# A change to a kernel

A Trainium2 kernel in raw Bass. Each change is traced through the code before it is run; then its result is given, and at the end why.

## The inputs

From the reference program:

~~~python
kernel_name = 'mk_gnn_resnorm_d1_gnn_r8_4e3f2a'
~~~

The reference program's inputs, by name, type and shape:

~~~text
x: float32 [1250, 768]
src: int32 [20000]
dst: int32 [20000]
L0_gnn_W1: float32 [768, 2048]
L0_gnn_att_src1: float32 [4, 512]
L0_gnn_att_dst1: float32 [4, 512]
L0_gnn_b1: float32 [2048]
L0_gnn_W2: float32 [2048, 768]
L0_gnn_att_src2: float32 [1, 768]
L0_gnn_att_dst2: float32 [1, 768]
L0_gnn_b2: float32 [768]
~~~

## The kernel

This version passes the check below. Parts that the changes do not touch are left out, as marked.

~~~python
from contextlib import ExitStack
import concourse.bass as bass
from concourse import mybir
F32 = mybir.dt.float32
F32R = mybir.dt.float32r
BF16 = mybir.dt.bfloat16
U16 = mybir.dt.uint16
I32 = mybir.dt.int32
ALU = mybir.AluOpType
ACT = mybir.ActivationFunctionType
AX = mybir.AxisListType
RMAX = bass.bass_isa.ReduceOp.max
N = 1250
E = 20000
B = 125
NB = N // B
PAIRS = E // (2 * B)
D = 768
H = 4
HC = 512
KD = D // 128
# ... lines 22 to 27 stand in the diff
EPS = 1e-5
MASKED = -1.0e30
BANK = 512
BB = 4
CW = BB * B
TCH = [(0, BB), (BB, 2 * BB), (2 * BB, NB)]
# ... lines 34 to 38 left out
def steps(eng, n, front, back, body):
    for j in range(front):
        body(j, j % 2)
    if n - back > front:
        with eng.Fori(front // 2, (n - back) // 2) as k:
            for u in range(2):
# ... lines 45 to 53 stand in the diff
    xT_d = nc.dram_tensor("xT_scratch", (NB, 128, KD * B), F32, kind="Internal").ap()
    hid_d = nc.dram_tensor("hidden_scratch", (N, HID), F32, kind="Internal").ap()
    with ExitStack() as ctx:
        def sem(name):
            return ctx.enter_context(nc.semaphore(name))
        cursor = [((nc.sbuf_base + 31) // 32) * 32]
        top = [cursor[0]]
        def sb(name, shape, dt):
            size = 1
            for s in shape[1:]:
                size *= s
            size *= {F32: 4, F32R: 4, I32: 4, BF16: 2, U16: 2}[dt]
            t = nc.alloc_sbuf_tensor_at(name, shape, dt, offset=cursor[0])
            cursor[0] += ((size + 31) // 32) * 32
            top[0] = max(top[0], cursor[0])
            return t
        C = sb("counts", [B, NB, N], U16)
        ident = sb("ident", [128, 128], F32)
        ident_b = sb("ident_b", [128, 128], BF16)
        colid = sb("colid", [B, N], U16)
# ... lines 74 to 86 left out
        al2 = sb("al2", [B, 2, NB], F32)
# ... lines 88 to 92 left out
        base0 = cursor[0]
        W1hi = sb("W1hi", [128, KD, HC], F32R)
        W1lo = sb("W1lo", [128, KD, HC], F32R)
        w1raw = sb("w1raw", [128, KD, HC], F32)
        hhi = sb("hhi", [B, NB, HC], F32R)
        hlo = sb("hlo", [B, NB, HC], F32R)
        base1 = cursor[0]
        cursor[0] = base1 - 2 * NB * HC * 4
        xall = sb("xall", [B, NB, D], F32)
        cursor[0] = base1
        xahi = sb("xahi", [128, KD, NB, B], F32R)
        xalo = sb("xalo", [128, KD, NB, B], F32R)
        base_attr = cursor[0]
        xt_raw = sb("xt_raw", [128, XR, KD * B], F32)
        cursor[0] = base_attr
        attr = sb("attr", [128, 2 * H, HC], F32)
# ... lines 109 to 111 left out
        junk_w = sb("junk_w", [128, 2, HC], BF16)
# ... lines 113 to 127 left out
        live_late = cursor[0]
        rows = sb("rows", [2 * H, N], F32)
        oh_src = sb("oh_src", [B, SLOTS, N], BF16)
# ... lines 131 to 134 left out
        cursor[0] = base1
        PThi = sb("PThi", [B, 2, NB, B], F32R)
        PTlo = sb("PTlo", [B, 2, NB, B], F32R)
        xr = sb("xr", [128, 2, 2, KD * B], F32R)
# ... lines 139 to 171 stand in the diff
        PS = ctx.enter_context(nc.psum_tensor("ps", [128, 8, BANK], F32))
        ld_edges = sem("ld_edges")
        ld_x = [sem(f"ld_x{i}") for i in range(NB // XL)]
# ... lines 175 to 177 left out
        xT_stored = [sem(f"xT_stored{i}") for i in range(XR)]
        ld_b1 = sem("ld_b1")
        ld_xf = [sem(f"ld_xf{i}") for i in range(2)]
# ... lines 181 to 187 stand in the diff
        consts = sem("consts")
        consts_v = sem("consts_v")
        edges_f = sem("edges_f")
# ... lines 191 to 200 left out
        xr_lo = sem("xr_lo")
# ... lines 202 to 205 left out
        mm_done = sem("mm_done")
# ... lines 207 to 226 left out
        m_done = sem("m_done")
# ... lines 228 to 235 left out
        pt_lo = sem("pt_lo")
        v_done = sem("v_done")
        neg_done = sem("neg_done")
# ... lines 239 to 244 stand in the diff
        ht_lo = sem("ht_lo")
        h2_ps = sem("h2_ps")
        h2_sb = sem("h2_sb")
        al2_done = sem("al2_done")
        bc2_ps = sem("bc2_ps")
        bc2_sb = sem("bc2_sb")
# ... lines 251 to 259 left out
        y_done = sem("y_done")
        def count_bank(s, c):
            return PS[0:B, 2 + 3 * s + c, 0:(TCH[c][1] - TCH[c][0]) * B]
# ... lines 263 to 268 stand in the diff
                    eng.value_load(rng_i[0:1, 2, b:b + 1], min_val=0, max_val=NB * QUADS))
        def at_pair(first, i, v):
            return nc.s_assert_within(first + 2 * i + v, 0, PAIRS - 1,
                                      skip_runtime_bounds_check_because="a block's steps end at the last pair")
# ... lines 273 to 277 left out
        def act_exp(act, g, s, buf):
            act.wait_ge(e_done, g + 1)
            act.wait_ge(m_done, g + 1)
            act.activation(buf[:, s, :], buf[:, s, :], ACT.Exp, scale=SLOPE, bias=expb[:, bass.ds(g, 1)]
                           ).then_inc(p_done, 1)
        def act_split(act, g, s, hi):
            act.wait_ge(t_done, g + 1)
            act.activation(hi[:, s, 0:8, :].rearrange("p (a b) n -> p a (b n)", a=2),
                           PS[0:B, 2:4, 0:4 * B], ACT.Copy)
            act.activation(hi[:, s, 8:10, :].rearrange("p b n -> p (b n)"),
                           PS[0:B, 4, 0:2 * B], ACT.Copy).then_inc(pt_hi, 1)
        def dve_max(dve, g, b, row, scr, dcol):
            dve.tensor_scalar(scr[:], C[:, bass.ds(b, 1), :].rearrange("p o n -> p (o n)"), 0.0, MASKED,
# ... lines 291 to 296 left out
            dve.scalar_tensor_tensor(mneg[:], mx[:], -1.0, dcol, ALU.mult, ALU.subtract).then_inc(m_neg, 1)
            dve.wait_ge(m_neg, g + 1)
            dve.scalar_tensor_tensor(negm[:, bass.ds(g, 1)], mneg[:], SLOPE, mneg[:], ALU.mult, ALU.min
                                     ).then_inc(m_sb, 1)
            dve.wait_ge(m_sb, g + 1)
            dve.scalar_tensor_tensor(expb[:, bass.ds(g, 1)], dcol, SLOPE, negm[:, bass.ds(g, 1)], ALU.mult, ALU.add
                                     ).then_inc(m_done, 1)
        def dve_counts(dve, g, b, s, buf):
            dve.wait_ge(p_done, g + 1)
            dve.scalar_tensor_tensor(buf[:, s, :], buf[:, s, :], 1.0,
                                     C[:, bass.ds(b, 1), :].rearrange("p o n -> p (o n)"),
# ... lines 308 to 311 left out
            dve.reciprocal(rden[:, bass.ds(g, 1)], deps[:]).then_inc(d_done, 1)
        def dve_split(dve, g, s, hi, lo):
            dve.wait_ge(pt_hi, g + 1)
            dve.tensor_tensor(lo[:, s, 0:8, :].rearrange("p (a b) n -> p a (b n)", a=2), PS[0:B, 2:4, 0:4 * B],
                              hi[:, s, 0:8, :].bitcast(F32).rearrange("p (a b) n -> p a (b n)", a=2), ALU.subtract)
            dve.tensor_tensor(lo[:, s, 8:10, :].rearrange("p b n -> p (b n)"), PS[0:B, 4, 0:2 * B],
                              hi[:, s, 8:10, :].bitcast(F32).rearrange("p b n -> p (b n)"), ALU.subtract
                              ).then_inc(pt_lo, 1)
        def pe_transpose(pe, g, s, buf):
            for bank, (lo, hi) in enumerate(TCH):
                for b in range(lo, hi):
                    t = pe.transpose(PS[0:B, 2 + bank, (b - lo) * B:(b - lo + 1) * B],
                                     buf[:, s, b * B:(b + 1) * B], ident[0:B, 0:B])
            t.then_inc(t_done, 1)
        @block.sync
        def _(sp):
# ... lines 328 to 332 left out
            def load_w1(h):
                sp.dma_start(w1raw[:], W1[:, h * HC:(h + 1) * HC].rearrange("(k p) c -> p k c", p=128)
# ... lines 335 to 342 left out
            sp.dma_start(attr[:, 0:H, :], as1.rearrange("(o h) c -> o h c", o=1).broadcast_to([128, H, HC])
                         ).then_inc(ld_att, 16)
            sp.dma_start(attr[:, H:2 * H, :], ad1.rearrange("(o h) c -> o h c", o=1).broadcast_to([128, H, HC])
# ... lines 346 to 348 left out
            for n in range(2 * KD):
                if n >= 3:
                    sp.wait_ge(wa_done, H * (n - 2))
                sp.dma_start(w1raw[:, 2 * (n % 3):2 * (n % 3) + 2, :],
                             W1[128 * (n // 2):128 * (n // 2) + 128, bass.ts(n % 2, 2 * HC)]
# ... lines 354 to 357 left out
            sp.wait_ge(mm_done, NB)
            sp.dma_start(b1row[:], b1.rearrange("(o n) -> o n", o=1).broadcast_to([B, HID])).then_inc(ld_b1, 16)
            def load_xf(h, j, s):
                if not (h == 1 and isinstance(j, int) and j < 2):
                    sp.wait_ge(xr_lo, NB * (h - 1) + j - 1)
                sp.dma_start(xf[:, s, :], xT_d[bass.ds(j, 1), :, :].rearrange("o p n -> p (o n)")).then_inc(ld_xf[s], 16)
# ... lines 364 to 374 stand in the diff
                steps(sp, NB, 0, 2, head)
                if h + 1 < H:
                    with sp.Fori(2, NB // 2) as k:
                        for u in range(2):
                            load_xf(h + 1, 2 * k + u, u)
                if h + 2 < H:
# ... lines 381 to 407 stand in the diff
            sp.wait_ge(al2_done, 2 * NB)
            sp.dma_start(b2row[:], b2.rearrange("(o n) -> o n", o=1).broadcast_to([B, D])).then_inc(ld_b2, 16)
            def load_xres(b, s):
                if not (isinstance(b, int) and b < 2):
                    sp.wait_ge(y_x, b - 1)
                sp.dma_start(xres[:, s, :], x[bass.ds(b * B, B), :]).then_inc(ld_xres[s], 16)
            def store_out(b, s):
                sp.wait_ge(y_done, b + 1)
                sp.dma_start(out[bass.ds(b * B, B), :], y[:, bass.ds(b, 1), :].rearrange("p o n -> p (o n)")
# ... lines 417 to 427 left out
        def _(pool):
            pool.memset(ident[:], 0.0).then_inc(consts, 1)
            pool.iota(colid[:], [[1, N]], base=0, channel_multiplier=0).then_inc(consts, 1)
# ... lines 431 to 441 left out
            pool.affine_select(out=ident[:], in_=ident[:], compare_op=ALU.not_equal, fill=1.0, base=0,
                               pattern=[[-1, 128]], channel_multiplier=1).then_inc(consts, 1)
            pool.wait_ge(plan, 6)
            pool.partition_all_reduce(keyr[:], key[:], PAIRS, RMAX).then_inc(keys_red, 1)
            def split_w1(h, k):
# ... lines 447 to 452 stand in the diff
            for k in range(KD):
                split_w1(0, k)
            for j in range(4):
                pool_add(pool, j, j % 2, prow, arow[:, H - 1, :])
            for h in range(H):
                def step(j, s):
# ... lines 459 to 461 left out
                        pool_add(pool, NB * h + j + 4, s, prow, arow[:, H - 1 - nh, :])
                    if h + 1 < H and not (isinstance(j, int) and j >= KD):
# ... lines 464 to 469 stand in the diff
                        for u in range(2):
                            split_x(h + 1, 2 * k + u, u)
                    pool_add(pool, NB * (h + 1) + 3, 1, prow, arow[:, H - 2 - h, :])
            def pow_var(b, s):
                pool.wait_ge(y_var, b + 1)
                pool.tensor_tensor(rstd[:, bass.ds(b, 1)], vpe[:], mhalf[:], ALU.pow).then_inc(y_pow, 1)
            for j in range(4):
                pool_add(pool, H * NB + j, j % 2, prow2, arow2[:])
            def step2(j, s):
                pow_var(j, s)
                if not isinstance(j, int):
                    pool_add(pool, H * NB + j + 4, s, prow2, arow2[:])
            steps(pool, NB, 0, 4, step2)
        @block.scalar
        def _(act):
            def copy_xT(j):
# ... lines 486 to 490 left out
                act.activation(xt_raw[:, r, 0:4 * B], PS[:, p, 0:4 * B], ACT.Copy)
                act.activation(xt_raw[:, r, 4 * B:KD * B], PS[:, p + 1, 0:2 * B], ACT.Copy).then_inc(xt_raw_done, 1)
            def split_x(h, j, s):
                act.wait_ge(ld_xf[s], 16 * (NB // 2) * (h - 1) + 8 * (j - s) + 16)
                if not (isinstance(j, int) and j < 2):
                    act.wait_ge(mm_done, 2 * NB * h + j - 1)
                act.activation(xr[:, s, 0, :], xf[:, s, :], ACT.Copy).then_inc(xr_hi, 1)
            def split_w1(k):
                act.activation(W1hi[:, bass.ds(k, 1), :], w1raw[:, bass.ds(k, 1), :], ACT.Copy).then_inc(w1_hi, 1)
            def split_h(h, j, s):
                act.wait_ge(mm_done, 2 * NB * h + j + 1)
                act.activation(hhi[:, bass.ds(j, 1), :].rearrange("p o c -> p (o c)"), PS[0:B, s, :], ACT.Copy
                               ).then_inc(h_hi, 1)
            def clear(b):
                if b >= 2:
                    act.wait_ge(c_done, b - 1)
                act.activation(PS[0:B, 2 + 3 * (b % 2):5 + 3 * (b % 2), 0:CW],
                               zero[:].rearrange("p (o n) -> p o n", o=1).broadcast_to([B, 3, CW]), ACT.Copy
                               ).then_inc(zeroed, 1)
            def one_hots(b):
                first, count, before = edge_steps(act, b)
                with act.Fori(0, count) as i:
                    turn = (before + i) % 2
                    for v in range(2):
                        pair = at_pair(first, i, v)
                        half = 2 * (before + i) + v
                        sq_v = oh_sq[:, bass.ds(turn, 1), v, :, :].rearrange("p o u n -> p (o u n)")
                        act.wait_ge(oh_free, 2 * half + 2)
                        for u in range(2):
                            sq = act.activation(sq_v[:, u * B:(u + 1) * B], colid[:, b * B:(b + 1) * B], ACT.Square, scale=-1.0,
                                                bias=ecol[:, u, bass.ds(pair, 1)])
                        sq.then_inc(sq_done, 1)
                        act.wait_ge(sq_done, half + 1)
                        act.activation(oh_dst[:, bass.ds(turn, 1), 2 * v:2 * v + 2, :].rearrange("p o u n -> p (o u n)"),
                                       sq_v, ACT.Relu, scale=-1.0, bias=one[:]).then_inc(ohd_done, 1)
            def counts_out(b):
# ... lines 527 to 529 left out
                act.activation(C[:, b, 0:2 * CW].rearrange("p (a n) -> p a n", a=2),
                               PS[0:B, 2 + 3 * s:4 + 3 * s, 0:CW], ACT.Copy)
                act.activation(C[:, b, 2 * CW:N], count_bank(s, 2), ACT.Copy).then_inc(c_done, 1)
            def row_out(to, set_):
                p = 2 + 3 * set_
                act.activation(to[:, 0:2 * CW].rearrange("p (a n) -> p a n", a=2), PS[0:B, p:p + 2, 0:CW], ACT.Copy)
                return act.activation(to[:, 2 * CW:N], count_bank(set_, 2), ACT.Copy)
# ... lines 537 to 541 left out
            for what, b in PROLOGUE:
                if what == "counts":
# ... lines 544 to 560 left out
                elif what == "fold" and b == 2 * KD - 1:
                    act.wait_ge(wa_done, 2 * H * KD)
                    act.activation(wahi[:], wa_f[:], ACT.Copy).then_inc(wa_hi, 1)
                elif what == "scores":
                    if b == 0:
                        split_h(0, NB - 3, 1)
                    for c in (range(2) if b == 0 else (2,)):
                        act.wait_ge(rows_ps, c + 1)
                        act.activation(rows[:, TCH[c][0] * B:TCH[c][1] * B],
                                       PS[0:2 * H, c % 2, 0:(TCH[c][1] - TCH[c][0]) * B], ACT.Copy).then_inc(rows_sb, 1)
                    if b == 1:
                        act.wait_ge(al_ps, 1)
                        act.activation(al[:], PS[0:B, 1, 0:2 * H * NB].rearrange("p (b v) -> p v b", v=2 * H), ACT.Copy
                                       ).then_inc(al_sb, 1)
                        counts_out(NB - 2)
            def scores(h, b, s):
                act_relu(act, s, prow, arow[:, H - 1 - h, :], al_up[:, h, bass.ds(b, 1)])
            act.wait_ge(al_sb, 1)
            act.activation(al_up[:], al[:, H:2 * H, :], ACT.Copy, scale=UP).then_inc(up_sb, 1)
            act.wait_ge(bc_ps, 1)
            row_out(arow[:, H - 1, :], 0).then_inc(bc_sb, 1)
# ... lines 582 to 590 left out
            for h in range(1, H):
                act.wait_ge(bc_ps, h + 1)
                row_out(arow[:, H - 1 - h, :], h % 2).then_inc(bc_sb, 1)
            act_split(act, 0, 0, PThi)
            scores(0, 2, 0)
# ... lines 596 to 601 stand in the diff
                    more = lambda n: not (h == H - 1 and isinstance(j, int) and j + n >= NB)
                    nxt = lambda n: (h + 1, j + n - NB) if isinstance(j, int) and j + n >= NB else (h, j + n)
# ... lines 604 to 606 left out
                    if more(2) and not last:
                        act.wait_ge(mm_done, 2 * NB * h + NB + j + 1)
                        act_split(act, g + 2, s, PThi)
                    act.wait_ge(v_done, g + 1)
                    if not (isinstance(j, int) and j < 2 and h == 0):
                        act.wait_ge(hid_stored[s], stored(h, j, s))
                    act.activation(ebuf[:, s, :], vbuf[:, s, :], ACT.Relu, scale=-1.0).then_inc(neg_done, 1)
                    act.wait_ge(neg_done, g + 1)
                    act.activation(ebuf[:, s, :], ebuf[:, s, :], ACT.Exp, scale=-1.0).then_inc(ex_done, 1)
                    if h + 1 < H and not (isinstance(j, int) and j >= KD):
# ... lines 617 to 622 stand in the diff
                def stored(h, j, s):
                    return 16 * (NB // 2) * h + 8 * (j - s)
                def split_w1_of(h1, k):
                    if isinstance(k, int) and k == 0:
                        act.wait_ge(ld_w1, 16 * (h1 + 1))
                        act.wait_ge(mm_done, 2 * NB * (h1 - 1) + NB)
                    split_w1(k)
                steps(act, NB, 2, 4, step)
                if h + 1 < H:
                    def make(j, s):
                        if not (isinstance(j, int) and j >= NB - 2):
                            split_x(h + 1, j + 2, s)
                        split_h(h + 1, j, s)
# ... lines 636 to 662 stand in the diff
                act.activation(h2hi[:, bass.ds(b, 1), :], h2f[:, bass.ds(b, 1), :], ACT.Copy).then_inc(h2_hi, 1)
            G2 = H * NB
# ... lines 665 to 680 stand in the diff
                    split_h2(2 * k + u, u)
            scores2(2, 0)
# ... lines 683 to 696 left out
            steps(act, NB, 0, 4, step2)
        @block.vector
        def _(dve):
# ... lines 700 to 716 left out
            dve.tensor_copy(ident_b[:], ident[:]).then_inc(consts_v, 1)
            dve.wait_ge(ecol_ps, 1)
            dve.tensor_copy(ecol[:].rearrange("p a n -> p (a n)"), PS[0:B, 7, 0:4 * PAIRS]).then_inc(ecol_sb, 1)
# ... lines 720 to 723 left out
            dve.tensor_tensor(rng_f[:, 1, :], keyr[0:1, 0:NB], rng_f[:, 3, :], ALU.subtract).then_inc(plan, 1)
# ... lines 725 to 742 left out
            dve.tensor_tensor(rng_f[:, 2, :], rng_f[:, 3, :], rng_f[:, 1, :], ALU.subtract)
# ... lines 744 to 747 left out
            def split_xT(j):
# ... lines 749 to 752 left out
                dve.tensor_tensor(xalo[:, :, j, :], raw, xahi[:, :, j, :].bitcast(F32), ALU.subtract).then_inc(xt_lo, 1)
            def split_h(h, j, s):
                dve.wait_ge(h_hi, NB * h + j + 1)
                dve.tensor_tensor(hlo[:, bass.ds(j, 1), :].rearrange("p o c -> p (o c)"), PS[0:B, s, :],
                                  hhi[:, bass.ds(j, 1), :].bitcast(F32).rearrange("p o c -> p (o c)"),
                                  ALU.subtract).then_inc(h_lo, 1)
            def fold(n):
                k, half = n // 2, n % 2
                dve.wait_ge(ld_wk[n % 3], 16 * (n // 3 + 1))
                for i, v in enumerate((2 * half, H + 2 * half, 2 * half + 1, H + 2 * half + 1)):
# ... lines 763 to 767 left out
            def one_hots(b):
                first, count, before = edge_steps(dve, b)
                with dve.Fori(0, count) as i:
                    for v in range(2):
                        pair = at_pair(first, i, v)
                        dve.wait_ge(oh_free, SLOTS * (before + i) + 2 * v + 2 + DSLOTS - SLOTS)
                        for u in range(2):
                            oh = dve.tensor_scalar(oh_src[:, 2 * v + u, :], colid[:], ecol[:, 2 + u, bass.ds(pair, 1)], None,
# ... lines 776 to 779 left out
            for what, b in PROLOGUE:
                if what == "counts":
# ... lines 782 to 790 left out
                elif what == "fold":
                    fold(b)
                    if b == 2 * KD - 1:
                        dve.wait_ge(wa_hi, 1)
                        dve.tensor_tensor(walo[:], wa_f[:], wahi[:].bitcast(F32), ALU.subtract).then_inc(wa_lo, 1)
            def maxima(h, b):
                dve_max(dve, NB * h + b, b, arow[:, H - 1 - h, :], nbr, al[:, H + h, bass.ds(b, 1)])
# ... lines 798 to 809 left out
            dve_counts(dve, 2, 2, 0, prow)
            dve_split(dve, 1, 1, PThi, PTlo)
# ... lines 812 to 817 stand in the diff
                    more = lambda n: not (h == H - 1 and isinstance(j, int) and j + n >= NB)
                    at = lambda n: j + n - NB if isinstance(j, int) and j + n >= NB else j + n
                    dve.wait_ge(mm_done, 2 * NB * h + NB + j + 1)
                    dve.wait_ge(d_done, g + 1)
                    dve.scalar_tensor_tensor(vbuf[:, s, :], PS[0:B, s, :], rden[:, bass.ds(g, 1)],
                                             b1row[:, h * HC:(h + 1) * HC], ALU.mult, ALU.add).then_inc(v_done, 1)
# ... lines 824 to 827 left out
                    if more(3):
                        dve_counts(dve, g + 3, at(3), 1 - s, prow)
# ... lines 830 to 835 stand in the diff
                steps(dve, NB, 0, 4, step)
                if h + 1 < H:
                    def make(j, s):
                        split_h(h + 1, j, s)
                        if not (isinstance(j, int) and j >= NB - 3):
# ... lines 841 to 859 stand in the diff
                if not (isinstance(b, int) and b == 0):
                    dve.wait_ge(al2_done, 2 * b)
                blk = h2f[:, bass.ds(b, 1), :].rearrange("p o n -> p (o n)")
                for v in range(2):
                    dve.scalar_tensor_tensor(a2junk[:, v, :], blk, 1.0, a2row[:, v, :], ALU.mult, ALU.mult,
                                             accum_out=al2[:, v, bass.ds(b, 1)]).then_inc(al2_done, 1)
            def h2_step(b, s):
                split_hT(2 * b + 2, 0)
                split_hT(2 * b + 3, 1)
                scores2(b, s)
            steps(dve, NB, 2, 2, lambda b, s: h2_step(b, s) if not (isinstance(b, int) and b == NB - 1) else scores2(b, s))
            G2 = H * NB
            def maxima2(b):
                dve_max(dve, G2 + b, b, arow2[:], nbr2, al2[:, 1, bass.ds(b, 1)])
            def split_h2(b, s):
                dve.wait_ge(h2_hi, b + 1)
# ... lines 876 to 887 stand in the diff
                    split_h2(2 * k + u, u)
            maxima2(2)
# ... lines 890 to 893 left out
            def step2(j, s):
                g = G2 + j
                more = lambda n: not (isinstance(j, int) and j + n >= NB)
                yb = y[:, bass.ds(j, 1), :]
                y2 = yb.rearrange("p o (a n) -> p (o a) n", a=2)
                y1 = yb.rearrange("p o n -> p (o n)")
                banks = PS[0:B, 0:2, 0:DH] if s == 0 else PS[0:B, 5:7, 0:DH]
                dve.wait_ge(mm2_done, j + 1)
                dve.wait_ge(d_done, g + 1)
                dve.scalar_tensor_tensor(y2, banks, rden[:, bass.ds(g, 1)],
                                         b2row[:].rearrange("p (a n) -> p a n", a=2), ALU.mult, ALU.add
# ... lines 905 to 916 left out
                for a in range(2):
                    last = dve.bn_stats(bnst[:, a, :], y1[:, a * DH:(a + 1) * DH])
# ... lines 919 to 927 left out
                dve.tensor_scalar(y1, y1, mv[:, 0:1],
                                  rstd[:, bass.ds(j, 1)], ALU.subtract, ALU.mult).then_inc(y_done, 1)
            def xres_loaded(j, s):
                return 8 * (j - s) + 16
            steps(dve, NB, 0, 4, step2)
        @block.tensor
        def _(pe):
            pe.wait_ge(consts, 8)
            pe.wait_ge(edges_f, 2)
            for n in range(4):
                t = pe.transpose(PS[0:B, 7, n * PAIRS:(n + 1) * PAIRS], (dst_f, src_f)[n // 2][:, n % 2, :],
                                 ident[0:PAIRS, 0:PAIRS])
            t.then_inc(ecol_ps, 1)
            def transpose_x(j, s):
# ... lines 942 to 948 left out
                for k in range(KD):
                    t = pe.transpose(PS[:, p + k // 4, (k % 4) * B:(k % 4 + 1) * B],
                                     xall[:, j, k * 128:(k + 1) * 128],
                                     ident[0:B, 0:B])
                t.then_inc(xt_ps, 1)
            def products(dst, parts, start, stop):
                (ahi, alo), (bhi, blo) = parts
                pe.matmul(dst, ahi, bhi, start=start, stop=False)
                pe.matmul(dst, ahi, blo, start=False, stop=False)
                return pe.matmul(dst, alo, bhi, start=False, stop=stop)
            def h_block(j):
# ... lines 960 to 965 left out
                for k in range(KD):
                    t = products(PS[0:B, j % 2, :], ((xahi[:, k, j, :], xalo[:, k, j, :]), (W1hi[:, k, :], W1lo[:, k, :])),
                                 k == 0, k == KD - 1)
                t.then_inc(mm_done, 1)
            def counts(b):
                s = b % 2
                pe.wait_ge(zeroed, b + 1)
                t = pe.matmul(PS[0:B, 2 + 3 * s + b // BB, (b % BB) * B:(b % BB + 1) * B], ident_b[0:B, 0:B],
# ... lines 974 to 977 left out
                with pe.Fori(0, count) as i:
                    turn = (before + i) % 2
                    for v in range(2):
                        pe.wait_ge(oh_done, 2 * (before + i) + v + 1)
                        pe.wait_ge(ohd_done, 2 * (before + i) + v + 1)
                        for slot in (2 * v, 2 * v + 1):
                            for c, (lo, hi) in enumerate(TCH):
                                t = pe.matmul(count_bank(s, c),
                                              oh_dst[:, bass.ds(turn, 1), slot, :].rearrange("p o n -> p (o n)"), oh_src[:, slot, lo * B:hi * B],
                                              start=False, stop=False, skip_group_check=True)
                        t.then_inc(oh_free, 2)
            def score_rows(c):
                lo, hi = TCH[c]
                for k in range(KD):
                    t = products(PS[0:2 * H, c % 2, 0:(hi - lo) * B],
                                 ((wahi[:, k, :], walo[:, k, :]), (xahi[:, k, lo:hi, :].rearrange("p b n -> p (b n)"),
# ... lines 994 to 1001 stand in the diff
            pe.wait_ge(ranges, 1)
            pe.wait_ge(consts_v, 3)
            for what, b in PROLOGUE:
                if what == "counts":
                    counts(b)
# ... lines 1007 to 1018 left out
                elif what == "scores":
# ... lines 1020 to 1022 left out
                    for j in range(NB):
                        t = pe.transpose(PS[0:B, 1, 2 * H * j:2 * H * (j + 1)], rows[:, j * B:(j + 1) * B],
                                         ident[0:2 * H, 0:2 * H])
# ... lines 1026 to 1028 left out
                    spread(lambda b: al[:, 0, b:b + 1], 0).then_inc(bc_ps, 1)
# ... lines 1030 to 1032 left out
            for h in range(1, H):
                if h >= 2:
                    pe.wait_ge(bc_sb, h - 1)
                spread(lambda b: al[:, h, b:b + 1], h % 2).then_inc(bc_ps, 1)
# ... lines 1037 to 1042 stand in the diff
                    if not (h == H - 1 and isinstance(j, int) and j == NB - 1):
                        pe.wait_ge(pc_done, g + 2)
                        pe.wait_ge(pt_lo, g + 1)
                        pe_transpose(pe, g + 1, 1 - s, prow)
                    else:
                        pe.wait_ge(pt_lo, g + 1)
                    if isinstance(j, int) and j < 2:
# ... lines 1050 to 1055 stand in the diff
                    t.then_inc(mm_done, 1)
                steps(pe, NB, 2, 2, step)
                if h + 1 < H:
                    def make(j, s):
                        if isinstance(j, int) and j < 2:
                            pe.wait_ge(w1_lo, KD * (h + 2))
                            pe.wait_ge(v_done, NB * (h + 1) - 1 + j)
                        else:
                            pe.wait_ge(h_lo, NB * (h + 1) + j - 1)
                        pe.wait_ge(xr_lo, NB * h + j + 1)
                        for k in range(KD):
                            t = products(PS[0:B, s, :],
                                         ((xr[:, s, 0, k * B:(k + 1) * B], xr[:, s, 1, k * B:(k + 1) * B]),
# ... lines 1069 to 1112 stand in the diff
            def step2(j, s):
                g = G2 + j
                if not (isinstance(j, int) and j == NB - 1):
# ... lines 1116 to 1122 left out
                for b in range(NB):
                    if isinstance(j, int) and j == 0:
                        pe.wait_ge(h2_lo, b + 1)
                    for a in range(2):
                        t = products(PS[0:B, 5 * s + a, 0:DH],
                                     ((PT2hi[:, s, b, :], PT2lo[:, s, b, :]),
                                      (h2hi[:, b, a * DH:(a + 1) * DH], h2lo[:, b, a * DH:(a + 1) * DH])),
                                     b == 0, b == NB - 1)
                t.then_inc(mm2_done, 1)
            steps(pe, NB, 2, 2, step2)
_INS = ["x", "src", "dst", "L0_gnn_W1", "L0_gnn_att_src1", "L0_gnn_att_dst1", "L0_gnn_b1",
        "L0_gnn_W2", "L0_gnn_att_src2", "L0_gnn_att_dst2", "L0_gnn_b2"]
def kernel(**inputs):
# ... lines 1136 to 1145 left out
    args.append(nc.dram_tensor("out_0", (N, D), F32, kind="ExternalOutput").ap())
# ... lines 1147 to 1149 left out
~~~

## The check

Each version is built for the chip and then run in the instruction-level simulator with its race detector on. The run must end, and the outputs must be finite and agree with the reference within bounds. A version can fail by a data race, a semaphore race, a deadlock, NaN or inf, wrong values, a read of memory that it has not written, or a refusal by the build. The simulator fills memory that was never written with NaN and refuses most reads of bytes that still belong to an earlier tile.

## Change 1, to the kernel above

~~~diff
--- before.py
+++ after.py
@@ -22,6 +22,8 @@
 HID = H * HC
 KC = HID // 128
 KH = KC // 2
+W2E = 6
+WR = 3
 DH = D // 2
 SLOPE = 0.2
 UP = 1 / SLOPE - 1
@@ -45,9 +47,9 @@
                 body(2 * k + u, u)
     for j in range(n - back, n):
         body(j, j % 2)
-PROLOGUE = ([("counts", 0), ("counts", 1), ("x", 0), ("h", 0), ("fold", 0), ("counts", 2), ("h", 1), ("fold", 1), ("fold", 2)]
-            + [("counts", 3), ("h", 2), ("fold", 3), ("fold", 4), ("counts", 4), ("h", 3), ("fold", 5), ("fold", 6)]
-            + [("counts", 5), ("h", 4), ("fold", 7), ("fold", 8), ("counts", 6), ("h", 5), ("fold", 9)]
+PROLOGUE = ([("counts", 0), ("counts", 1), ("x", 0), ("h", 0), ("counts", 2), ("h", 1), ("fold", 0), ("fold", 1)]
+            + [("counts", 3), ("h", 2), ("fold", 2), ("fold", 3), ("counts", 4), ("h", 3), ("fold", 4), ("fold", 5)]
+            + [("counts", 5), ("h", 4), ("fold", 6), ("fold", 7), ("counts", 6), ("h", 5), ("fold", 8), ("fold", 9)]
             + [("counts", 7), ("h", 6), ("fold", 10), ("counts", 8), ("h", 7), ("fold", 11)]
             + [("scores", 0), ("scores", 1), ("counts", 9)])
 def gat_kernel(nc, x, src, dst, W1, as1, ad1, b1, W2, as2, ad2, b2, out):
@@ -139,33 +141,39 @@
         b1row = sb("b1row", [B, HID], F32)
         vbuf = sb("vbuf", [B, 2, HC], F32)
         ebuf = sb("ebuf", [B, 2, HC], F32)
+        arow_at = cursor[0]
         arow = sb("arow", [B, H, N], F32)
         assert cursor[0] - N * 4 >= base1 + 2 * NB * KD * B * 4
         prow = sb("prow", [B, 2, N], F32)
+        heads_last = cursor[0]
         nbr = sb("nbr", [B, N], BF16)
         assert cursor[0] <= live_late
         xf = sb("xf", [128, 2, KD * B], F32)
         cursor[0] = base0
-        W2hi = sb("W2hi", [128, KC, D], F32R)
-        W2lo = sb("W2lo", [128, KC, D], F32R)
+        W2p = sb("W2p", [128, KC, 2, D], F32R)
+        assert base0 + W2E * 2 * D * 4 <= base0 + 3 * KD * HC * 4
         h2f = sb("h2f", [B, NB, D], F32)
-        hThi = sb("hThi", [128, 2, KH, B], F32R)
-        hTlo = sb("hTlo", [128, 2, KH, B], F32R)
+        base2 = cursor[0]
+        cursor[0] = (arow_at + N * 4 + 31) // 32 * 32
+        assert base2 <= cursor[0] and cursor[0] + 2 * KH * B * 4 <= arow_at + H * N * 4
+        hT = sb("hT", [128, 2, 2, KH, B], F32R)
+        a2row = sb("a2row", [B, 2, D], F32)
+        a2junk = sb("a2junk", [B, 2, D], BF16)
+        cursor[0] = max(cursor[0], heads_last)
+        w2raw = sb("w2raw", [128, WR, D], F32)
         hblk = sb("hblk", [B, 2, HID], F32)
-        a2row = sb("a2row", [B, 2, D], F32)
-        w2raw = sb("w2raw", [128, 3, D], F32)
-        a2junk = sb("a2junk", [B, 2, D], BF16)
         cursor[0] = base0
         h2hi = sb("h2hi", [B, NB, D], F32R)
         h2lo = sb("h2lo", [B, NB, D], F32R)
         prow2 = sb("prow2", [B, 2, N], F32)
         PT2hi = sb("PT2hi", [B, 2, NB, B], F32R)
         PT2lo = sb("PT2lo", [B, 2, NB, B], F32R)
+        b2row = sb("b2row", [B, D], F32)
+        assert cursor[0] <= base0 + 2 * KC * D * 4
+        cursor[0] = base2
         arow2 = sb("arow2", [B, N], F32)
-        assert cursor[0] <= base0 + 2 * KC * D * 4
-        cursor[0] = base0 + 2 * KC * D * 4 + NB * D * 4
+        assert cursor[0] <= arow_at + N * 4 + 2 * KH * B * 4
         y = sb("y", [B, NB, D], F32)
-        b2row = sb("b2row", [B, D], F32)
         xres = sb("xres", [B, 2, D], F32)
         nbr2 = sb("nbr2", [B, N], BF16)
         assert top[0] <= nc.sbuf_usable_end, (top[0], nc.sbuf_usable_end)
@@ -181,7 +189,7 @@
         hid_stored = [sem(f"hid_stored{i}") for i in range(2)]
         ld_hb = [sem(f"ld_hb{i}") for i in range(2)]
         ld_a2 = sem("ld_a2")
-        ld_w2 = [sem(f"ld_w2{i}") for i in range(3)]
+        ld_w2 = [sem(f"ld_w2{i}") for i in range(WR)]
         ld_b2 = sem("ld_b2")
         ld_xres = [sem(f"ld_xres{i}") for i in range(2)]
         out_stored = sem("out_stored")
@@ -239,6 +247,7 @@
         ex_done = sem("ex_done")
         hid_done = sem("hid_done")
         w2_hi = sem("w2_hi")
+        w2_lo_p = sem("w2_lo_p")
         w2_lo = sem("w2_lo")
         ht_ps = sem("ht_ps")
         ht_hi = sem("ht_hi")
@@ -263,6 +272,17 @@
         def x_banks(s):
             return (0, 5, 2)[s]
         block = ctx.enter_context(nc.Block())
+        def w2_lo_done(eng, c):
+            if c < W2E:
+                eng.wait_ge(w2_lo_p, c + 1)
+            else:
+                eng.wait_ge(w2_lo, c - W2E + 1)
+        def h2_banks(s):
+            return PS[0:B, 2 - 2 * s:4 - 2 * s, 0:DH]
+        def w2_early(j):
+            return {6: (0, 1), 7: (2, 3), 8: (4,), 9: (5,)}.get(j, ())
+        def ht_banks(half):
+            return (PS[:, 5:7, :], PS[:, 4:8:3, :])[half]
         def edge_steps(eng, b):
             return (eng.value_load(rng_i[0:1, 0, b:b + 1], min_val=0, max_val=PAIRS - 2),
                     eng.value_load(rng_i[0:1, 1, b:b + 1], min_val=1, max_val=QUADS),
@@ -364,11 +384,30 @@
             def store_hid(h, j, s):
                 sp.wait_ge(hid_done, NB * h + j + 1)
                 sp.dma_start(hid_d[bass.ds(j * B, B), h * HC:(h + 1) * HC], ebuf[:, s, :]).then_inc(hid_stored[s], 16)
+            def load_w2(c):
+                if c >= WR:
+                    sp.wait_ge(w2_hi, c - WR + 1)
+                    w2_lo_done(sp, c - WR)
+                sp.dma_start(w2raw[:, c % WR, :], W2[128 * c:128 * c + 128, :]).then_inc(ld_w2[c % WR], 16)
+            def load_hb(b, s):
+                if isinstance(b, int) and b < 2:
+                    sp.wait_ge(hid_stored[s], 8 * (H - 1) * NB + 16)
+                else:
+                    sp.wait_ge(ht_ps, 2 * b - 2)
+                sp.dma_start(hblk[:, s, :], hid_d[bass.ds(b * B, B), :]).then_inc(ld_hb[s], 16)
             for h in range(H):
+                if h == H - 1:
+                    for c in range(WR):
+                        load_w2(c)
                 if h + 1 < H:
                     load_xf(h + 1, 0, 0)
                     load_xf(h + 1, 1, 1)
                 def head(j, s):
+                    if h == H - 1 and isinstance(j, int) and s == 0:
+                        for c in range(WR, 2 * WR):
+                            load_w2(c)
+                        for i in range(2):
+                            load_hb(i, i)
                     store_hid(h, j, s)
                     if h + 1 < H and isinstance(j, int):
                         load_xf(h + 1, 2 + s, s)
@@ -381,27 +420,16 @@
                     sp.wait_ge(w1_hi, KD * (h + 2))
                     sp.wait_ge(w1_lo, KD * (h + 2))
                     load_w1(h + 2)
+            for c in range(2 * WR, 2 * WR + 2):
+                load_w2(c)
             sp.wait_ge(mm_done, 2 * H * NB)
             sp.wait_ge(v_done, H * NB)
+            sp.dma_start(a2row[:, 0, :], as2.broadcast_to([B, D])).then_inc(ld_a2, 16)
+            sp.dma_start(a2row[:, 1, :], ad2.broadcast_to([B, D])).then_inc(ld_a2, 16)
+            for c in range(2 * WR + 2, KC):
+                load_w2(c)
             for i in range(2):
                 sp.wait_ge(hid_stored[i], 16 * H * NB // 2)
-            def load_w2(c):
-                if c >= 3:
-                    sp.wait_ge(w2_hi, c - 2)
-                    sp.wait_ge(w2_lo, c - 2)
-                sp.dma_start(w2raw[:, c % 3, :], W2[128 * c:128 * c + 128, :]).then_inc(ld_w2[c % 3], 16)
-            def load_hb(b, s):
-                if not (isinstance(b, int) and b < 2):
-                    sp.wait_ge(ht_ps, 2 * b - 2)
-                sp.dma_start(hblk[:, s, :], hid_d[bass.ds(b * B, B), :]).then_inc(ld_hb[s], 16)
-            load_hb(0, 0)
-            for c in range(3):
-                load_w2(c)
-            load_hb(1, 1)
-            sp.dma_start(a2row[:, 0, :], as2.broadcast_to([B, D])).then_inc(ld_a2, 16)
-            sp.dma_start(a2row[:, 1, :], ad2.broadcast_to([B, D])).then_inc(ld_a2, 16)
-            for c in range(3, KC):
-                load_w2(c)
             with sp.Fori(1, NB // 2) as k:
                 for u in range(2):
                     load_hb(2 * k + u, u)
@@ -447,6 +475,10 @@
                 pool.wait_ge(w1_hi, KD * h + k + 1)
                 pool.tensor_tensor(W1lo[:, bass.ds(k, 1), :], w1raw[:, bass.ds(k, 1), :],
                                    W1hi[:, bass.ds(k, 1), :].bitcast(F32), ALU.subtract).then_inc(w1_lo, 1)
+            def split_w2(c):
+                pool.wait_ge(w2_hi, c + 1)
+                pool.tensor_tensor(W2p[:, c, 1, :], w2raw[:, c % WR, :], W2p[:, c, 0, :].bitcast(F32), ALU.subtract
+                                   ).then_inc(w2_lo_p, 1)
             def split_x(h, j, s):
                 pool.wait_ge(xr_hi, NB * (h - 1) + j + 1)
                 pool.tensor_tensor(xr[:, s, 1, :], xf[:, s, :], xr[:, s, 0, :].bitcast(F32), ALU.subtract).then_inc(xr_lo, 1)
@@ -464,6 +496,9 @@
                         split_w1(h + 1, j)
                     if h + 1 < H and isinstance(j, int) and j in (KD, KD + 1):
                         split_x(h + 1, j - KD, s)
+                    if h == H - 1 and isinstance(j, int):
+                        for c in w2_early(j):
+                            split_w2(c)
                 steps(pool, NB, 0, 4, step)
                 if h + 1 < H:
                     with pool.Fori(1, NB // 2) as k:
@@ -596,6 +631,15 @@
             act_split(act, 1, 1, PThi)
             scores(0, 3, 1)
             act_exp(act, 2, 0, prow)
+            def split_hT(n, b, half):
+                if not (isinstance(b, int) and b == 0):
+                    act.wait_ge(h2_ps, n - 1)
+                act.wait_ge(ht_ps, n + 1)
+                act.activation(hT[:, half, 0, :, :].rearrange("p (a k) n -> p a (k n)", a=2),
+                               ht_banks(half)[:, :, 0:4 * B], ACT.Copy).then_inc(ht_hi, 1)
+            def split_w2(c):
+                act.wait_ge(ld_w2[c % WR], 16 * (c // WR + 1))
+                act.activation(W2p[:, c, 0, :], w2raw[:, c % WR, :], ACT.Copy).then_inc(w2_hi, 1)
             for h in range(H):
                 def step(j, s):
                     g = NB * h + j
@@ -617,6 +661,11 @@
                         split_w1_of(h + 1, j)
                     if h + 1 < H and isinstance(j, int) and j in (KD, KD + 1):
                         split_x(h + 1, j - KD, s)
+                    if h == H - 1 and isinstance(j, int):
+                        for c in w2_early(j):
+                            split_w2(c)
+                        if j == NB - 2:
+                            split_hT(0, 0, 0)
                     if more(4) and not last:
                         act.wait_ge(t_done, g + 3)
                         scores(nxt(4)[0], nxt(4)[1], s)
@@ -636,27 +685,26 @@
                     steps(act, NB, 0, 2, make)
                     act_split(act, NB * (h + 1) + 1, 1, PThi)
                     scores(h + 1, 3, 1)
-            def split_hT(n, b, half):
-                if not (isinstance(b, int) and b == 0):
-                    act.wait_ge(h2_ps, n - 1)
-                act.wait_ge(ht_ps, n + 1)
-                act.activation(hThi[:, half, :, :].rearrange("p (a k) n -> p a (k n)", a=2),
-                               PS[:, 4 + 2 * half:6 + 2 * half, 0:4 * B], ACT.Copy).then_inc(ht_hi, 1)
             def h2_out(b, s):
                 act.wait_ge(h2_ps, 2 * b + 2)
                 act.activation(h2f[:, bass.ds(b, 1), :].rearrange("p o (a n) -> p (o a) n", a=2),
-                               PS[0:B, 2 * s:2 * s + 2, 0:DH], ACT.Copy).then_inc(h2_sb, 1)
-            split_hT(0, 0, 0)
-            for c in range(KC):
-                act.wait_ge(ld_w2[c % 3], 16 * (c // 3 + 1))
-                act.activation(W2hi[:, c, :], w2raw[:, c % 3, :], ACT.Copy).then_inc(w2_hi, 1)
-                if c == 2:
-                    split_hT(1, 0, 1)
+                               h2_banks(s), ACT.Copy).then_inc(h2_sb, 1)
+            split_hT(1, 0, 1)
+            act.wait_ge(mm_done, 2 * H * NB)
+            for c in range(W2E, KC):
+                split_w2(c)
+            for i in range(2):
+                act.wait_ge(hid_stored[i], 16 * H * NB // 2)
             def h2_step(b, s):
                 split_hT(2 * b + 2, b + 1, 0)
                 split_hT(2 * b + 3, b + 1, 1)
                 h2_out(b, s)
-            steps(act, NB, 2, 2, lambda b, s: h2_step(b, s) if not (isinstance(b, int) and b == NB - 1) else h2_out(b, s))
+            def last_block(b, s):
+                act.wait_ge(bc2_ps, 1)
+                act.activation(arow2[:, 0:2 * CW].rearrange("p (a n) -> p a n", a=2), PS[0:B, 5:7, 0:CW], ACT.Copy
+                               ).then_inc(bc2_sb, 1)
+                h2_out(b, s)
+            steps(act, NB, 2, 2, lambda b, s: h2_step(b, s) if not (isinstance(b, int) and b == NB - 1) else last_block(b, s))
             act.wait_ge(h2_ps, 2 * NB)
             act.wait_ge(h2_sb, NB)
             def split_h2(b, s):
@@ -665,16 +713,17 @@
             def scores2(b, s):
                 act_relu(act, s, prow2, arow2[:], al2_up[:, bass.ds(b, 1)])
             split_h2(0, 0)
-            split_h2(1, 1)
-            act.wait_ge(bc2_ps, 1)
-            row_out(arow2, 1).then_inc(bc2_sb, 1)
-            act.wait_ge(bc2_sb, 1)
+            act.wait_ge(al2_done, 2 * NB)
             act.activation(al2_up[:], al2[:, 1, :], ACT.Copy, scale=UP).then_inc(up_sb, 1)
+            act.wait_ge(bc2_ps, 2)
+            act.activation(arow2[:, 2 * CW:N], count_bank(1, 2), ACT.Copy).then_inc(bc2_sb, 1)
             act.wait_ge(up_sb, 2)
+            act.wait_ge(bc2_sb, 2)
             scores2(0, 0)
             scores2(1, 1)
             act_exp(act, G2, 0, prow2)
             act_exp(act, G2 + 1, 1, prow2)
+            split_h2(1, 1)
             act_split(act, G2, 0, PT2hi)
             with act.Fori(1, NB // 2) as k:
                 for u in range(2):
@@ -812,6 +861,12 @@
             dve.wait_ge(c_done, NB)
             dve.wait_ge(bc_sb, H)
             dve.wait_ge(ld_b1, 16)
+            def split_hT(n, half):
+                dve.wait_ge(ht_hi, n + 1)
+                dve.tensor_tensor(hT[:, half, 1, :, :].rearrange("p (a k) n -> p a (k n)", a=2),
+                                  ht_banks(half)[:, :, 0:4 * B],
+                                  hT[:, half, 0, :, :].bitcast(F32).rearrange("p (a k) n -> p a (k n)", a=2),
+                                  ALU.subtract).then_inc(ht_lo, 1)
             for h in range(H):
                 def step(j, s):
                     g = NB * h + j
@@ -830,6 +885,8 @@
                     last = isinstance(j, int) and j == NB - 1
                     if more(2) and not last:
                         dve_split(dve, g + 2, s, PThi, PTlo)
+                    if h == H - 1 and isinstance(j, int) and j == NB - 2:
+                        split_hT(0, 0)
                     dve.wait_ge(ex_done, g + 1)
                     dve.scalar_tensor_tensor(ebuf[:, s, :], ebuf[:, s, :], -1.0, vbuf[:, s, :], ALU.add, ALU.max
                                              ).then_inc(hid_done, 1)
@@ -841,19 +898,11 @@
                             maxima(h + 1, j + 3)
                     steps(dve, NB, 0, 4, make)
                     dve_split(dve, NB * (h + 1) + 1, 1, PThi, PTlo)
-            def split_hT(n, half):
-                dve.wait_ge(ht_hi, n + 1)
-                dve.tensor_tensor(hTlo[:, half, :, :].rearrange("p (a k) n -> p a (k n)", a=2),
-                                  PS[:, 4 + 2 * half:6 + 2 * half, 0:4 * B],
-                                  hThi[:, half, :, :].bitcast(F32).rearrange("p (a k) n -> p a (k n)", a=2),
-                                  ALU.subtract).then_inc(ht_lo, 1)
-            split_hT(0, 0)
-            for c in range(KC):
+            split_hT(1, 1)
+            for c in range(W2E, KC):
                 dve.wait_ge(w2_hi, c + 1)
-                dve.tensor_tensor(W2lo[:, c, :], w2raw[:, c % 3, :], W2hi[:, c, :].bitcast(F32), ALU.subtract
+                dve.tensor_tensor(W2p[:, c, 1, :], w2raw[:, c % WR, :], W2p[:, c, 0, :].bitcast(F32), ALU.subtract
                                   ).then_inc(w2_lo, 1)
-                if c == 2:
-                    split_hT(1, 1)
             dve.wait_ge(ld_a2, 32)
             def scores2(b, s):
                 dve.wait_ge(h2_sb, b + 1)
@@ -876,12 +925,12 @@
                 dve.tensor_tensor(h2lo[:, bass.ds(b, 1), :], h2f[:, bass.ds(b, 1), :],
                                   h2hi[:, bass.ds(b, 1), :].bitcast(F32), ALU.subtract).then_inc(h2_lo, 1)
             split_h2(0, 0)
-            split_h2(1, 1)
-            dve.wait_ge(bc2_sb, 1)
+            dve.wait_ge(bc2_sb, 2)
             maxima2(0)
             maxima2(1)
             dve_counts(dve, G2, 0, 0, prow2)
             dve_counts(dve, G2 + 1, 1, 1, prow2)
+            split_h2(1, 1)
             dve_split(dve, G2, 0, PT2hi, PT2lo)
             with dve.Fori(1, NB // 2) as k:
                 for u in range(2):
@@ -994,8 +1043,8 @@
                                    xalo[:, k, lo:hi, :].rearrange("p b n -> p (b n)"))),
                                  k == 0, k == KD - 1)
                 t.then_inc(rows_ps, 1)
-            def spread(col, set_):
-                for b in range(NB):
+            def spread(col, set_, lo=0, hi=NB):
+                for b in range(lo, hi):
                     t = pe.matmul(PS[0:B, 2 + 3 * set_ + b // BB, (b % BB) * B:(b % BB + 1) * B],
                                   col(b).broadcast_to([B, B]), ident[0:B, 0:B], start=True, stop=True)
                 return t
@@ -1037,6 +1086,15 @@
             pe.wait_ge(bc_sb, 3)
             pe.wait_ge(pc_done, 1)
             pe_transpose(pe, 0, 0, prow)
+            def transpose_h(b, s, half):
+                if half == 0:
+                    pe.wait_ge(ld_hb[s], 8 * (b - s) + 16)
+                if not (isinstance(b, int) and b == 0):
+                    pe.wait_ge(ht_lo, 2 * b + half - 1)
+                for k in range(KH):
+                    t = pe.transpose(ht_banks(half)[:, k // 4, (k % 4) * B:(k % 4 + 1) * B],
+                                     hblk[:, s, (half * KH + k) * 128:(half * KH + k + 1) * 128], ident[0:B, 0:B])
+                t.then_inc(ht_ps, 1)
             for h in range(H):
                 def step(j, s):
                     g = NB * h + j
@@ -1050,6 +1108,8 @@
                         pe.wait_ge(h_lo, NB * (h + 1))
                     else:
                         pe.wait_ge(v_done, g - 1)
+                    if h == H - 1 and isinstance(j, int) and j == NB - 1:
+                        transpose_h(0, 0, 0)
                     for b in range(NB):
                         t = products(PS[0:B, s, :], ((PThi[:, s, b, :], PTlo[:, s, b, :]), (hhi[:, b, :], hlo[:, b, :])),
                                      b == 0, b == NB - 1)
@@ -1069,44 +1129,39 @@
                                           (W1hi[:, k, :], W1lo[:, k, :])), k == 0, k == KD - 1)
                         t.then_inc(mm_done, 1)
                     steps(pe, NB, 2, 0, make)
-            pe.wait_ge(v_done, H * NB)
-            def transpose_h(b, s, half):
-                if half == 0:
-                    pe.wait_ge(ld_hb[s], 8 * (b - s) + 16)
-                if not (isinstance(b, int) and b == 0):
-                    pe.wait_ge(ht_lo, 2 * b + half - 1)
-                for k in range(KH):
-                    t = pe.transpose(PS[:, 4 + 2 * half + k // 4, (k % 4) * B:(k % 4 + 1) * B],
-                                     hblk[:, s, (half * KH + k) * 128:(half * KH + k + 1) * 128], ident[0:B, 0:B])
-                t.then_inc(ht_ps, 1)
             def mm_half(b, s, half):
                 pe.wait_ge(ht_lo, 2 * b + half + 1)
                 for k in range(KH):
                     c = half * KH + k
                     if isinstance(b, int) and b == 0:
-                        pe.wait_ge(w2_lo, c + 1)
+                        w2_lo_done(pe, c)
                     for a in range(2):
-                        t = products(PS[0:B, 2 * s + a, 0:DH],
-                                     ((hThi[:, half, k, :], hTlo[:, half, k, :]),
-                                      (W2hi[:, c, a * DH:(a + 1) * DH], W2lo[:, c, a * DH:(a + 1) * DH])),
+                        t = products(h2_banks(s)[:, a, :],
+                                     ((hT[:, half, 0, k, :], hT[:, half, 1, k, :]),
+                                      (W2p[:, c, 0, a * DH:(a + 1) * DH], W2p[:, c, 1, a * DH:(a + 1) * DH])),
                                      c == 0, c == KC - 1)
                 t.then_inc(h2_ps, 1)
-            transpose_h(0, 0, 0)
             transpose_h(0, 0, 1)
             def h2_block(b, s):
-                if not (isinstance(b, int) and b < 2):
+                if isinstance(b, int) and b < 2:
+                    pe.wait_ge(v_done, H * NB - 1 + b)
+                else:
                     pe.wait_ge(h2_sb, b - 1)
                 mm_half(b, s, 0)
                 if not (isinstance(b, int) and b == NB - 1):
                     transpose_h(b + 1, 1 - s, 0)
+                else:
+                    pe.wait_ge(al2_done, 2 * b)
+                    pe.wait_ge(ht_lo, 2 * NB)
+                    spread(lambda n: al2[:, 0, n:n + 1], 1, 0, 2 * BB).then_inc(bc2_ps, 1)
                 mm_half(b, s, 1)
                 if not (isinstance(b, int) and b == NB - 1):
                     transpose_h(b + 1, 1 - s, 1)
             steps(pe, NB, 2, 2, h2_block)
             pe.wait_ge(al2_done, 2 * NB)
-            spread(lambda b: al2[:, 0, b:b + 1], 1).then_inc(bc2_ps, 1)
+            spread(lambda n: al2[:, 0, n:n + 1], 1, 2 * BB, NB).then_inc(bc2_ps, 1)
             G2 = H * NB
-            pe.wait_ge(bc2_sb, 1)
+            pe.wait_ge(bc2_sb, 2)
             pe.wait_ge(h2_sb, NB)
             pe.wait_ge(pc_done, G2 + 1)
             pe_transpose(pe, G2, 0, prow2)
~~~

### Trace

1. Hunks in order.
 - Constants: `W2E = 6`, `WR = 3`. `PROLOGUE` reorders the folds.
 - SBUF: `W2p` replaces `W2hi`/`W2lo`. `hT` lies over `arow` and the start of `prow`, `a2row`/`a2junk` over `prow`, and `w2raw`, `hblk` follow. `b2row`, `arow2`, `y` move.
 - Semaphores: `w2_lo_p` is new. Helpers `w2_lo_done`, `h2_banks`, `w2_early`, `ht_banks` are new.
 - SP: `load_w2(0..2)` at the start of head 3, `load_w2(3..5)` and `load_hb(0..1)` at j = 8, the rest later.
 - Pool: `split_w2` for c = 0..5 at j = 6..9.
 - ACT: `split_w2` and `split_hT(0,0,0)` move into head 3; `arow2` is copied in two parts.
 - DVE: `split_hT(0, 0)` at j = 8; c = 6..15 remain after the heads.
 - PE: `transpose_h(0,0,0)` at j = 9; the spread into banks 5..7 is cut at 2*BB; the old wait on `v_done` moves into `h2_block`.

2. Byte map from `base1`, with `base0 = base1 - 77824`. `PThi` and `PTlo` take 10016 each and `xr` 12000, to 32032. `b1row` ends at 40224, `vbuf` at 44320, `ebuf` at 48416, which is `arow_at`. `arow` ends at 68416, `prow` at 78432, which is `heads_last`. `nbr` is 78432..80960 and `xf` is 80960..86976, slot 0 at 80960..83960 and slot 1 at 83960..86960.
 New side: `W2p` is 98304 bytes and `h2f` 30720, so `base2` is 51200. `hT` starts at 53440 and ends at 69440, `a2row` ends at 75584, `a2junk` at 78656. Then `max(78656, 78432)` gives 78656, and `w2raw` is 78656..87872: slot 0 to 81728, slot 1 to 84800, slot 2 to 87872. `hblk` ends at 104256.

3. Do the asserts hold? 6*2*768*4 = 36864 against 3*6*512*4 = 36864: equal, allowed. 51200 <= 53440, and 53440 + 8000 = 61440 <= 68416. The h2 phase from `base0` sums to 61440 + 10016 + 20032 + 3072 = 94560 <= 98304. `arow2` ends at 56224 <= 61416. The printed asserts hold. The late total grows from 102016 to 104256 past `base1`; lines 74 to 92 are left out, so the sum against `sbuf_usable_end` cannot be formed.

4. Is early `hT` half 0 safe? It covers 53440..61440, inside `arow` slots 1..3. Head 3 uses `arow[:, H - 1 - h, :]`, slot 0, at 48416..53416. Half 1 reaches 69440 and its lo part touches `prow` slot 0, but DVE writes that part after `dve.wait_ge(ht_hi, n + 1)`, which follows ACT's `act.wait_ge(ht_ps, n + 1)` with n = 1, and PE reaches that transpose after every head matmul. Block 38, the last user of `prow` slot 0, is transposed earlier. Both halves hold.

5. Are `W2p` chunks 0..5 safe at j = 6..9 of head 3? They cover W1 storage only. ACT at j = 6 has passed head 3's `mm_done` waits, and head 3's W1 products end at count 70. `hhi`/`hlo` are covered by chunks 6 and later, which wait for `mm_done` 80. The count is 10 + 40 + 30 = 80, so the wait is met.

6. Who still owns the bytes of `w2raw` when head 3 begins on SP? The code is `if h == H - 1: for c in range(WR): load_w2(c)`. Inside `load_w2`, `if c >= WR:` guards both waits, so c = 0, 1, 2 issue with no wait at all. Order must therefore come from SP's earlier waits.

7. SP trips just before: h = 2 runs `steps(sp, NB, 0, 2, head)`, whose last wait is `hid_done` 30. Then `sp.Fori(2, NB // 2)` issues `load_xf(3, j, s)` for j = 4..9. For j = 4 the wait is `xr_lo` >= 10*2 + 3 = 23; for j = 8 it is 27; for j = 9 it is 28. `h + 2 < H` is 4 < 4, false, so no W1 load or wait follows. The next instructions are the three `w2raw` DMAs.

8. At `xr_lo` = 28, Pool has finished head 3's x blocks 0..7. Blocks 8 and 9 have just been sent to `xf` slots 0 and 1. SP has waited for neither `ld_xf` count, nor for ACT's `activation(xr[:, s, 0, :], xf[:, s, :], ...)`, nor for Pool's subtract that reads `xf`. ACT must even wait for `mm_done` 60 + 8 - 1 = 67 before block 8.
 `w2raw` slot 0 writes 78656..81728, overlapping `xf` slot 0 at 80960. `w2raw` slot 1 writes 81728..84800, across both `xf` slots. `w2raw` slot 2 covers the rest of `xf` slot 1. So the W2 DMAs write bytes that two pending `xf` DMAs write and that ACT and Pool are still to read.

9. Could the common SP queue order the DMAs? The Trainium skill's DMA page says that two DMAs through the same engine or queue are not ordered and that only the completion semaphore gives order. That concerns write against write. The readers on ACT and Pool have no edge to the W2 DMA either way. No printed line closes it.

10. `nbr` too: `w2raw` slot 0 overlaps 78656..80960 of it. `xr_lo` 28 means ACT passed `mm_done` 66, so PE finished make block 5, which waited for `h_lo` 34, DVE's `split_h(3, 3)`. Before that DVE ran `maxima(3, j + 3)` for j up to 2, through block 5. Maxima 6..9 write `nbr` later with nothing between them and the DMA. This is a second unordered pair.

11. Do the later loads repair or deadlock? `load_w2(3)` waits for `w2_hi` 1 and `w2_lo_p` 1, raised at j = 6, and SP waits at j = 8, before `store_hid` of 8. `load_w2(5)` needs c = 2, raised at j = 7. ACT's c = 4 and 5 at j = 8 and 9 wait for loads that SP issues then. ACT at j = 8 needs `hid_stored` of block 6, already issued. No cycle appears.
 `load_hb(0, 0)` waits for `hid_stored[0]` >= 240 + 16 = 256, block 0 of head 3; ACT's reuse wait on `ebuf` keeps the block 2 store from filling that count.

12. PSUM: `ht_banks(0)` is banks 5, 6 and `ht_banks(1)` banks 4, 7. `h2_banks(0)` is 2, 3 and `h2_banks(1)` 0, 1. Block 0 starts after `v_done` 39 and block 1 after 40, which frees bank 1 of the last head product. The partial spread into 5, 6 waits for `ht_lo` 20, after the last DVE read. ACT's copy waits for `bc2_ps`. No bank clash shows.

13. Weighing: the `w2raw` load over live `xf` and `nbr` is unordered on every schedule, because the only SP waits stop at `xr_lo` 28. It comes before any of the new head 3 work. The unseen space total is the remaining doubt, which would be a build refusal. The forecast is a data race, met at the first W2 DMAs, with spoiled x blocks 8 and 9 as its possible effect on values.

Verdict before the run: it fails with a data race (chance of passing: 5 in 100).

### Result

The version failed with a data race.

~~~text
RaceCondition: Single-core race (core 0)
WRITE(w2raw_122) without proper synchronization with prior op WRITE(nbr_115) which is DVE instruction #860, but this WRITE is only synchronized with DVE instructions through #841. The current op is SDMA packets on HWDGE queue of SP (qSPDynamicHW) engines 0,1,2,3,4,5,6,7,8,9,10,11,12,13,14,15 (#96 on engine 0).
Prior Instruction I-5342 : DVE TENSOR_TENSOR_REDUCE_ADD_MAX out=[dt.bfloat16@nbr_115_set:[[1250, 125], [1, 1250]], dt.float32@mx_61_set:[[1, 125], [1, 1]]] in=[dt.bfloat16@nbr_115_set:[[1250, 125], [1, 1250]], dt.float32@arow_113_set:[[5000, 125], [1, 1250]], -300000000000000000000000000000000000000, 1] isa_opcode=174 verify=True op_name=TENSOR_TENSOR_REDUCE_ADD_MAX rd1_en=True subdim=0 shape=CustomDveShape.TTSS imm2=0.0 row=2 perf_max=0 stateful=False 
Current Instruction I-419 :  SP DMACopy out=[dt.float32@w2raw_122_set:[[2304, 128], [1, 768]]] in=[dt.float32@in_L0_gnn_W2_set:[[768, 128], [1, 768]]] queue=qSPDynamicHW mode=Copy oob_is_err=True cce_op=AluOpType.bypass single_packet=False ant_dge_precooked=True  update:S[ld_w20]+=16
~~~

## Trying a fix

Step 10 found the reported pair: w2raw_122 is the unguarded `load_w2(0)`, #860 a head 3 `nbr` maximum, #841 the last DVE instruction reached through `xr_lo`. Step 8's `xf` pair remains too. SP must wait for `m_done` 40 and `xr_lo` 30 before the loads.

~~~diff
--- before.py
+++ after.py
@@ -398,4 +398,6 @@
             for h in range(H):
                 if h == H - 1:
+                    sp.wait_ge(xr_lo, NB * (H - 1))
+                    sp.wait_ge(m_done, NB * H)
                     for c in range(WR):
                         load_w2(c)
~~~

`xr_lo` 30 follows the last `xf` DMA and its ACT and Pool readers; `m_done` 40 follows the last `nbr` maximum of the heads. Both are raised before head 3's steps from x blocks SP has already issued, so no deadlock should follow. No bytes move. The remaining risk is another unordered pair among the relocated buffers, or in left-out lines, that this first race hid. Chance of passing: 84 in 100.

The patched version passed the check.

The run confirms that the two waits together remove the reported race and show no other; the patched version was not run on a chip. The patch cures the fault, although neither wait was tested alone. Slots 1 and 2 of `w2raw` lie past `nbr`, so their loads do not need the wait for `m_done`. Given up is overlap of the first three W2 loads with the last maxima and x splits. That `m_done` covers `nbr` rests partly on left-out lines.

## Why change 1 failed

The deciding rule, from the code and the message, is that a DMA into reused bytes must be ordered by semaphores, directly or through other waits, after every earlier use of them by another engine. Before the change these lines were protected twice: `w2raw` lay beyond `nbr` and `xf`, and SP loaded it after `mm_done` 80 and `v_done` 40. A chip is exposed too, because nothing orders the two writers: a late `nbr` write can spoil W2 chunk 0 (not run).

The trace in hindsight. The forecast of a data race was right, and step 10 holds. The byte map of step 2, recounted, holds.

Step 7 is false where it says of the `head` steps "whose last wait is `hid_done` 30". After that store, `head` at j = 9 calls `load_xf(3, 3, 1)`, which waits for `xr_lo` 22. The later bound of 28 stands.

Steps 8 and 9 name a second overlap, with `xf`; the message does not report it. The patched version closes it with `xr_lo` 30.

The doubt about total space in steps 3 and 13 rested on left-out lines. The version ran as far as the race check, so the build did not refuse it.

To carry over. When a load is moved earlier and its buffer laid over older ones, list every old buffer under its bytes, and check that the load is ordered, directly or through other waits, after the last use of each, above all for first loads that skip the ring's waits.
